# A change to a kernel

A Trainium2 kernel in raw Bass. Each change is traced through the code before it is run; then its result is given, and at the end why.

## The inputs

From the reference program:

~~~python
kernel_name = 'mk_seq_preln_d2_jaxref_r8_9f4d85'
~~~

The reference program's inputs, by name, type and shape:

~~~text
L0_attn_hidden_states: float32 [1, 1024, 256]
L0_attn_Wq: float32 [256, 256]
L0_attn_Wk: float32 [256, 256]
L0_attn_Wv: float32 [256, 256]
L0_attn_Wo: float32 [256, 256]
L0_attn_gamma: float32 [16]
L0_attn_beta: float32 [16]
L0_ffn_router_weight: float32 [16, 256]
L0_ffn_e_bias: float32 [16]
L0_ffn_w_up: float32 [16, 256, 128]
L0_ffn_w_down: float32 [16, 128, 256]
L0_ffn_shared_up: float32 [256, 512]
L0_ffn_shared_down: float32 [512, 256]
L1_attn_wq_down: float32 [256, 192]
L1_attn_wq_nope: float32 [192, 2048]
L1_attn_wq_rope: float32 [192, 1024]
L1_attn_wkv_down: float32 [256, 64]
L1_attn_wv_up: float32 [64, 3072]
L1_attn_wk_nope: float32 [64, 2048]
L1_attn_wk_rope: float32 [64, 1024]
L1_attn_wo: float32 [3072, 256]
L1_ffn_gate_w: float32 [704, 256]
L1_ffn_up_w: float32 [704, 256]
L1_ffn_down_w: float32 [256, 704]
L1_ffn_gate_s: float32 [704]
L1_ffn_up_s: float32 [704]
L1_ffn_down_s: float32 [256]
~~~

## The kernel

This version passes the check below. Parts that the changes do not touch are left out, as marked.

~~~python
import numpy as np
import concourse.bass as bass
from concourse import mybir
from contextlib import ExitStack
F32 = mybir.dt.float32
F32R = mybir.dt.float32r
BF16 = mybir.dt.bfloat16
ALU = mybir.AluOpType
ACT = mybir.ActivationFunctionType
AX = mybir.AxisListType
P = 128
T = 1024
NT = T // P
D = 256
NC = D // P
EPS = 1e-5
H0, D0 = 16, 16
SLOTS = 8
NSH = 4
NR = 16
NE = NSH + NR
# ... lines 22 to 24 left out
DN, DR = 128, 64
QR, KVR = 192, 64
DV = DN + DR
SCALE = 1.0 / float(DN + DR) ** 0.5
# ... lines 29 to 32 left out
def build(nc, x, consts, wqkv, wo0, wr, up, down, wd, wqn, wkn, wqr, wkr, wv, wo1, rope, gu, gsus, dnw, ds, out,
          stop_after=99, dbg=None):
    ctx = ExitStack()
    with ctx:
# ... lines 37 to 41 left out
        X, XN, XTH, XTL = place(0, ("X", [P, NT, D], F32), ("XN", [P, NT, D], F32),
                                ("XTH", [P, NC, T], F32R), ("XTL", [P, NC, T], F32R))
        (IDF, IDB, MASKB, CST, STAT, MV, VE, RSTD, HALF, ROPE, WRR, WRH, WRL, RT, CMB, GSUS, DS) = place(
            32, ("IDF", [P, P], F32), ("IDB", [P, P], BF16), ("MASKB", [P, P], BF16), ("CST", [P, 208], F32),
            ("STAT", [P, NT, 6], F32), ("MV", [P, NT, 2], F32), ("VE", [P, 64], F32), ("RSTD", [P, 64], F32),
            ("HALF", [P, 64], F32), ("ROPE", [P, 2, NT, DR], F32), ("WRR", [P, NC, NR], F32),
            ("WRH", [P, NC, NR], F32R), ("WRL", [P, NC, NR], F32R), ("RT", [P, 8, P], F32),
            ("CMB", [P, NT, NE], F32), ("GSUS", [P, 2, NF], F32), ("DS", [P, D], F32))
        Y, SQ, WC, WS, BETAC, BH, BL, ONE = place(
            48, ("Y", [P, NT, 2, H0, D0], F32), ("SQ", [P, 2, 2 * H0, D0], F32), ("WC", [P, NC, 2 * D], F32),
            ("WS", [P, NC * 2 * H0 + 1], F32), ("BETAC", [1, 2, D0], F32), ("BH", [1, 2 * D], F32R),
# ... lines 53 to 56 left out
        SLT, VA = place(108, ("SLT", [P, 2, NT, H0, SLOTS, D0], BF16), ("VA", [P, NT, H0, D0 + 1], F32))
        VS, SD = place(181, ("VS", [P, NT, 2, H0], F32), ("SD", [P, NT, 2, H0], F32))
        AT, VR = place(181, ("AT", [P, 2, 2304], F32), ("VR", [P, 2, NT, D0 + 1], F32))
        (OT4,) = place(16, ("OT4", [P, H0 // 4, T], F32))
        STK = place(88, ("STK", [P, 2, 2, T], BF16))[0]
        (OT0,) = place(108, ("OT0", [P, NC, T], F32))
        UP, DOWN = place(48, ("UP", [P, NE, NC, MI], F32), ("DOWN", [P, NE, D], F32))
# ... lines 64 to 86 left out
        PS = ctx.enter_context(nc.psum_tensor("PS", [P, 8, 512], F32))
        made = {}
        def sem(name):
            if name not in made:
                made[name] = ctx.enter_context(nc.semaphore(name))
            return made[name]
        loads = {}
        def mm3(o, left, right, start=True, stop=True):
            (lh, ll), (rh, rl) = left, right
            nc.tensor.matmul(o, lh, rh, start=start, stop=False)
            nc.tensor.matmul(o, lh, rl, start=False, stop=False)
            return nc.tensor.matmul(o, ll, rh, start=False, stop=stop)
        def f(ap):
            return ap.bitcast(F32)
# ... lines 101 to 114 stand in the diff
                g = slice(2 * j, 2 * j + 2)
                nc.gpsimd.tensor_scalar(VE[:, g], MV[:, g, 1], 1.0, EPS, ALU.mult, ALU.add).then_inc(sem(f"ln{k}_ve"), 1)
                pool.wait_ge(sem(f"ln{k}_ve"), j + 1)
# ... lines 118 to 127 stand in the diff
            pe.wait_ge(sem(f"ln{k}_xn"), 2 * j + 2)
            if j >= 2:
                pe.wait_ge(sem(f"ln{k}_lo"), j - 1)
            bank = PS[:, banks[j % 2], :].rearrange("p (c t) -> p c t", c=NC)
            for i in range(2):
                for c in range(NC):
                    last = nc.tensor.transpose(bank[:, c, i * P:(i + 1) * P],
                                               XN[:, 2 * j + i, c * P:(c + 1) * P], IDF[:, :])
            last.then_inc(sem(f"ln{k}_tr"), 1)
        def ln_act(act, k, banks):
            for j in range(NT // 2):
# ... lines 139 to 151 stand in the diff
            pool.wait_ge(sem(name), value)
            pool.sem_inc(sem("pool_waited"), 1)
        def tile(tt):
            return slice(tt * P, (tt + 1) * P)
        def qk_bank(tt):
            return PS[:, 2 + tt % 6, :]
        BASE = [0, 1, 3, 6]
        NB = 4
        OPS, SPB = 4, (6, 7)
        LN_BANKS = (0, 1)
        def l0_scores(pe, h, p, g):
            for j in range(g + 1):
                n = BASE[g] + j
                if not (isinstance(h, int) and 10 * h + n < NB):
# ... lines 166 to 171 left out
        def l0_stack(pe, h, qk):
            if not (isinstance(h, int) and 2 * h + qk == 0):
                pe.wait_ge(sem("l0_stke"), 2 * h + qk)
            for tt in range(NT):
                last = nc.tensor.matmul(PS[:, SPB[tt // 4], (tt % 4) * P:(tt % 4 + 1) * P],
                                        SLT[:, qk, tt, bass.ds(h, 1), :, :].rearrange("p o s d -> p (o s d)"),
                                        IDB[:, :], start=True, stop=True)
            last.then_inc(sem("l0_stk"), 1)
        def l0_av(pe, h, p, g):
# ... lines 181 to 183 left out
            if not (isinstance(h, int) and h == 0 and g < 2):
                pe.wait_ge(sem("l0_oev"), 4 * h + g - 1)
            at = AT[:, g % 2, 0:2048].rearrange("p (s t) -> p s t", s=8)
            o = PS[0:D0 + 1, OPS + g % 2, 0:256]
# ... lines 188 to 222 left out
        def dve_stack_out(dve, h, p, qk):
            dve.wait_ge(sem("l0_stk"), 2 * h + qk + 1)
            if not (isinstance(h, int) and h < 2):
# ... lines 226 to 228 left out
        def dve_values(dve, h, p):
            if not (isinstance(h, int) and h < 2):
                dve.wait_ge(sem("l0_av"), 4 * (h - 1))
            nc.vector.tensor_copy(VR[:, p], VA[:, :, bass.ds(h, 1), :].rearrange("p t o e -> p t (o e)"))\
                .then_inc(sem("l0_vr"), 1)
        def dve_out(dve, h, r, g):
            dve.wait_ge(sem("l0_av"), 4 * h + g + 1)
            dst = OT4[32 * r:32 * r + D0 + 1, :, :].rearrange("p q t -> p (q t)")
            nc.vector.tensor_copy(dst[:, bass.ds((h - r) * (T // 4) + 256 * g, 256)], PS[0:D0 + 1, OPS + g % 2, 0:256])\
# ... lines 238 to 250 left out
        def loop_heads4(eng, one):
            one(0, 0, first=True)
            with eng.Fori(0, (H0 - 4) // 4) as i:
# ... lines 254 to 256 left out
            one(H0 - 3, 1)
            one(H0 - 2, 2)
            one(H0 - 1, 3, final=True)
        def loop_heads(eng, one):
            one(0, 0, first=True)
            with eng.Fori(0, H0 // 2 - 1) as i:
                one(2 * i + 1, 1)
                one(2 * i + 2, 0)
            one(H0 - 1, 1, final=True)
        def moe_split(pool, e, p):
            if not (isinstance(e, int) and e < 2):
                pool_wait(pool, "m_up", 2 * e - 2)
            src = UP[:, bass.ds(e, 1), :, :].rearrange("p o c i -> p (o c) i")
            nc.gpsimd.tensor_copy(UPH[:, p], src).then_inc(sem("m_hi"), 1)
            pool_wait(pool, "m_hi", 2 * e + 1)
            nc.gpsimd.tensor_tensor(UPL[:, p], src, f(UPH[:, p]), ALU.subtract).then_inc(sem("m_split"), 1)
            if not (isinstance(e, int) and e < 2):
                pool_wait(pool, "m_dn", 4 * e - 4)
            src = DOWN[:, bass.ds(e, 1), :].rearrange("p o d -> p (o d)")
            nc.gpsimd.tensor_copy(DNH[:, p], src).then_inc(sem("m_hi"), 1)
            pool_wait(pool, "m_hi", 2 * e + 2)
            nc.gpsimd.tensor_tensor(DNL[:, p], src, f(DNH[:, p]), ALU.subtract).then_inc(sem("m_dsplit"), 1)
        def moe_up(pe, e, p):
            pe.wait_ge(sem("m_split"), e + 1)
            for n in range(2):
                if not (isinstance(e, int) and e < 2):
                    pe.wait_ge(sem("m_relu"), 2 * (e - 2) + n + 1)
                for c in range(NC):
                    last = mm3(PS[:, 2 * p + n, :], (UPH[:, p, c, :], UPL[:, p, c, :]),
                               xt(c, slice(512 * n, 512 * n + 512)), start=(c == 0), stop=(c == NC - 1))
                last.then_inc(sem("m_up"), 1)
        def moe_down(pe, e, p):
            for b in range(4):
# ... lines 290 to 293 left out
                if not (isinstance(e, int) and e < 1):
                    pe.wait_ge(sem("m_acc"), 8 * (e - 1) + 2 * b + 2)
                for i in range(2):
                    last = mm3(PS[:, 4 + b, 256 * i:256 * i + 256], (AH[:, p, tile(2 * b + i)], AL[:, p, tile(2 * b + i)]),
                               (DNH[:, p, :], DNL[:, p, :]))
                last.then_inc(sem("m_dn"), 1)
        def moe_act(act, e, p):
            for n in range(2):
                act.wait_ge(sem("m_up"), 2 * e + n + 1)
                if not (isinstance(e, int) and e < 1):
                    act.wait_ge(sem("m_al"), 2 * e - 1 + n)
                nc.scalar.activation(RELU[:, n, :], PS[:, 2 * p + n, :], ACT.Relu).then_inc(sem("m_relu"), 1)
                act.wait_ge(sem("m_relu"), 2 * e + n + 1)
                if not (isinstance(e, int) and e < 2):
                    act.wait_ge(sem("m_dn"), 4 * e - 4)
                nc.scalar.activation(AH[:, p, 512 * n:512 * n + 512], RELU[:, n, :], ACT.Square).then_inc(sem("m_ah"), 1)
                act.wait_ge(sem("m_ah"), 2 * e + n + 1)
                nc.scalar.activation(RELU[:, n, :], RELU[:, n, :], ACT.Square).then_inc(sem("m_sq"), 1)
        def moe_lo(dve, e, p):
            for n in range(2):
# ... lines 314 to 330 stand in the diff
            pe.wait_ge(sem("ld_prod"), 64)
            for half in range(2):
                for m, (r0, r1) in enumerate(((0, P), (P, QR))):
                    bank = 2 * m + half
                    for i in range(8):
                        last = nc.tensor.matmul(PS[0:r1 - r0, bank, 64 * i:64 * i + 64], WQN[:, 8 * half + i, r0:r1],
                                                WKN[:, 8 * half + i, :], start=True, stop=True)
                last.then_inc(sem("p_wn"), 1)
            pe.wait_ge(sem("m_acc"), 8 * NE)
# ... lines 340 to 346 left out
        def l1_products_out(act):
            for half in range(2):
                act.wait_ge(sem("p_wn"), half + 1)
                cols = slice(H1 * DR + 512 * half, H1 * DR + 512 * half + 512)
                nc.scalar.copy(WRN[:, 0, cols], PS[:, half, :]).then_inc(sem("wn"), 1)
                nc.scalar.copy(WRN[0:QR - P, 1, cols], PS[0:QR - P, 2 + half, :]).then_inc(sem("wn"), 1)
# ... lines 353 to 356 left out
        LN2_BANKS = (6, 7)
        def l1_latents(pe):
# ... lines 359 to 361 left out
            for n in range(2):
                pe.wait_ge(sem("ln2_lo"), 2 * n + 2)
                for m in range(2):
                    for c in range(NC):
                        last = mm3(PS[:, 2 * m + n, :], (WDH[:, c, tile(m)], WDL[:, c, tile(m)]),
                                   xt(c, slice(512 * n, 512 * n + 512)), start=(c == 0), stop=(c == NC - 1))
                    last.then_inc(sem("lat"), 1)
            for tt in range(NT):
                for c in range(NC):
                    last = mm3(PS[:, 4, tt * KVR:(tt + 1) * KVR], xt(c, tile(tt)),
# ... lines 372 to 394 left out
        def l1_rotate(dve, tt):
            co = ROPE[:, 0, tt, :].unsqueeze(1).to_broadcast([P, H1, DR])
            h = DR // 2
            for name, banks, buf, ready in (("q_rot", (0, 2), TQ, 3 * tt + 1), ("k_rot", (4, 6), TK, 3 * tt + 3)):
# ... lines 399 to 401 left out
                src = PS[:, banks[0]:banks[1], :].rearrange("p b (h d) -> p (b h) d", d=DR)
                a, b = (buf[:, i, :].rearrange("p (h d) -> p h d", d=DR) for i in range(2))
                nc.vector.tensor_tensor(a, src, co, ALU.mult).then_inc(sem(name), 1)
                for j in range(2):
                    si = ROPE[:, 1, tt, j * h:(j + 1) * h].unsqueeze(1).to_broadcast([P, H1, h])
                    nc.vector.tensor_tensor(b[:, :, j * h:(j + 1) * h], src[:, :, (1 - j) * h:(2 - j) * h], si,
                                            ALU.mult).then_inc(sem(name), 1)
        def l1_sums(pool, tt):
# ... lines 410 to 414 left out
            for e, cols in ((0, slice(0, DR)), (1, slice(2 * P - DR, 2 * P))):
                nc.gpsimd.tensor_tensor(dst[:, :, cols], a[:, :, e], b[:, :, e], ALU.add).then_inc(sem("q_sum"), 1)
# ... lines 417 to 419 left out
            nc.gpsimd.tensor_tensor(KTOK[:, tt % 2, :], TK[:, 0, :], TK[:, 1, :], ALU.add).then_inc(sem("k_sum"), 1)
# ... lines 421 to 426 left out
        def l1_transpose(pe, tt):
            pe.wait_ge(sem("q_sum"), 2 * tt + 2)
            pe.wait_ge(sem("q_un"), tt + 1)
            for g in range(6):
# ... lines 431 to 436 left out
                for i in range(4):
                    col = (4 * (g % 4) + i) * P
                    last = nc.tensor.transpose(PS[:, 6 + g % 2, i * P:(i + 1) * P], src[:, tt % 2, col:col + P], IDF[:, :])
                last.then_inc(sem("q_tr" if g < 4 else "k_tr"), 1)
        def l1_transposed(act, tt):
            for g in range(6):
                act.wait_ge(sem("q_tr" if g < 4 else "k_tr"), 4 * tt + g + 1 if g < 4 else 2 * tt + g - 3)
                dst = (QT if g < 4 else KT)[:, 4 * (g % 4):4 * (g % 4) + 4, tile(tt)]
                nc.scalar.activation(dst, PS[:, 6 + g % 2, :].rearrange("p (h t) -> p h t", h=4), ACT.Copy,
                                     scale=SCALE if g < 4 else 1.0).then_inc(sem("qk_t"), 1)
# ... lines 447 to 455 left out
        def back(h, n, k, total):
            if n - k >= 0:
                return h, n - k
            return None if isinstance(h, int) and h == 0 else (h - 1, n - k + total)
# ... lines 460 to 490 left out
        def a_transpose(pe, h, i):
            pe.wait_ge(sem("a_p"), 8 * h + i + 1)
            tt, w = ORDER[i], p_view(i)
            for b in range(1 + tt // 4):
# ... lines 495 to 497 left out
                for sb in range(4 * b, min(tt + 1, 4 * b + 4)):
                    last = nc.tensor.transpose(PS[:, PT_BANKS + n % 2, tile(sb % 4)], w[:, tile(sb)], IDF[:, :])
# ... lines 500 to 529 left out
        def ring_rows(p):
            return slice(0, DR) if p == 0 else slice(DR, P)
        def key_rows(h, p):
            return KT[ring_rows(p), :, :].rearrange("p q t -> p (q t)")[:, bass.ds((h - p) * (T // 2), T)]
        def a_hi(act, h, p, what):
            if not (isinstance(h, int) and h < 2):
                act.wait_ge(sem("a_s"), 8 * (h - 1))
            if what == 0:
                nc.scalar.copy(QH[:, p, :], QT[:, bass.ds(h, 1), :].rearrange("p o t -> p (o t)"))\
# ... lines 539 to 543 left out
        def a_lo(pool, h, p):
            r = ring_rows(p)
            pool_wait(pool, "a_hi", 2 * h + 1)
            nc.gpsimd.tensor_tensor(QL[:, p, :], QT[:, bass.ds(h, 1), :].rearrange("p o t -> p (o t)"),
                                    f(QH[:, p, :]), ALU.subtract).then_inc(sem("a_lo"), 1)
            pool.wait_ge(sem("a_hi"), 2 * h + 2)
            pool_wait(pool, "a_lo", 2 * h + 1)
            nc.gpsimd.tensor_tensor(KL[r, p, :], key_rows(h, p), f(KH[r, p, :]), ALU.subtract).then_inc(sem("a_lo"), 1)
            pool_wait(pool, "a_lo", 2 * h + 2)
        def a_exp(act, h, i):
# ... lines 554 to 556 left out
            col = bass.ds(8 * h + ORDER[i], 1)
            nc.scalar.activation(p_view(i), s_view(i), ACT.Exp, bias=NM[:, col], accum_out=LS[:, col])\
# ... lines 559 to 566 left out
        def a_max(dve, h, i):
            dve.wait_ge(sem("a_s"), 8 * h + i + 1)
            nc.vector.tensor_reduce(NM[:, bass.ds(8 * h + ORDER[i], 1)], s_view(i), axis=AX.X, op=ALU.max, negate=True)\
                .then_inc(sem("a_m"), 1)
        def a_out(dve, h, i, p):
            dve.wait_ge(sem("a_o"), 8 * h + i + 1)
            c = ORDER[i] * P + p * KVR
            nc.vector.tensor_copy(QT[:, bass.ds(h - p, 1), c:c + KVR].rearrange("p o d -> p (o d)"),
# ... lines 575 to 582 left out
        def a_weights_sum(dve, h):
            dve.wait_ge(sem("a_p"), 8 * h + 8)
            nc.vector.reciprocal(RL[:, bass.ds(8 * h, NT)], LS[:, bass.ds(8 * h, NT)]).then_inc(sem("a_rl"), 1)
        def a_normalise(pool, h, p):
            pool_wait(pool, "a_rl", h + 1)
            pool_wait(pool, "a_n", 8 * h + 8)
            o = QT[:, bass.ds(h - p, 1), :].rearrange("p o (t d) -> p (o t) d", d=P)[:, :, p * KVR:(p + 1) * KVR]
            nc.gpsimd.tensor_tensor(o, o, RL[:, bass.ds(8 * h, NT)].unsqueeze(2).to_broadcast([P, NT, KVR]),
                                    ALU.mult).then_inc(sem("a_on"), 1)
        def o1_banks(tt):
            return (0, 1) if tt % 2 == 0 else (4, 5)
        def o1_transpose(pe, tt):
# ... lines 595 to 597 left out
            for q in range(H1 // 2):
                last = nc.tensor.transpose(PS[:, o1_banks(tt)[q // 4], tile(q % 4)],
                                           QT[:, 2 * q, tile(tt)], IDF[:, :])
                if q % 4 == 3:
                    last.then_inc(sem("o1_tr"), 1)
        def o1_project(pe, tt):
            pe.wait_ge(sem("o1_ta"), tt + 1)
            pe.wait_ge(sem("o1_td"), tt + 1)
            if tt >= 2:
                pe.wait_ge(sem("x3"), tt - 1)
# ... lines 608 to 619 left out
        LN3_BANKS = (6, 7)
        def ff_split(pool, k):
# ... lines 622 to 625 left out
            nc.gpsimd.tensor_tensor(GUL[:, k % 2], GU[:, k], f(GUH[:, k % 2]), ALU.subtract).then_inc(sem("ff_w"), 1)
        def ff_up(pe, k):
# ... lines 628 to 630 left out
            for j in range(2):
                for n in range(2):
                    if k == 0:
                        pe.wait_ge(sem("ln3_lo"), 2 * n + 2)
                    for c in range(NC):
                        last = mm3(PS[:, 4 * (k % 2) + 2 * j + n, :],
                                   (GUH[:, k % 2, NC * j + c, :], GUL[:, k % 2, NC * j + c, :]),
                                   xt(c, slice(512 * n, 512 * n + 512)), start=(c == 0), stop=(c == NC - 1))
# ... lines 639 to 641 left out
            return PS[:, b:b + 2, :].rearrange("p b n -> p (b n)")
        def ff_act(act, k):
            act.wait_ge(sem("ff_gu"), k + 1)
            if k >= 2:
                act.wait_ge(sem("ff_h"), k - 1)
            nc.scalar.activation(EX[:, k % 2, :], gu_banks(k, 0), ACT.Silu, scale=GSUS[:, 0, k:k + 1])\
                .then_inc(sem("ff_ex"), 1)
        def ff_gate(dve, k):
# ... lines 650 to 667 stand in the diff
            hi = RT[:, 4, 0:64].rearrange("p (g a) -> p g a", a=2)
            lo = RT[:, 4, 64:128].rearrange("p (g a) -> p g a", a=2)
            V.tensor_tensor(hi, s4[:, :, :, 0], s4[:, :, :, 1], ALU.max)
            step(V.tensor_tensor(lo, s4[:, :, :, 0], s4[:, :, :, 1], ALU.min))
            t1, t2, t3, gs = (RT[:, 5, 32 * k:32 * k + 32] for k in range(4))
            V.tensor_tensor(t1, hi[:, :, 0], hi[:, :, 1], ALU.max)
            V.tensor_tensor(t2, hi[:, :, 0], hi[:, :, 1], ALU.min)
            step(V.tensor_tensor(t3, lo[:, :, 0], lo[:, :, 1], ALU.max))
            step(V.tensor_tensor(t2, t2, t3, ALU.max))
            step(V.tensor_tensor(gs, t1, t2, ALU.add))
            g3 = gs.rearrange("p (t g) -> p t g", g=NGRP)
            other = g3.unsqueeze(2).to_broadcast([P, NT, NGRP, NGRP])
            own = g3.unsqueeze(3).to_broadcast([P, NT, NGRP, NGRP])
            gt = RT[:, 6, :].rearrange("p (t g o) -> p t g o", t=NT, g=NGRP)
            eq = RT[:, 7, :].rearrange("p (t g o) -> p t g o", t=NT, g=NGRP)
            V.tensor_tensor(gt, other, own, ALU.is_gt)
            step(V.tensor_tensor(eq, other, own, ALU.is_equal))
            tri = LTRI.unsqueeze(1).to_broadcast([P, NT, NR])
            step(V.tensor_tensor(RT[:, 7, :].rearrange("p (t e) -> p t e", t=NT),
                                 RT[:, 7, :].rearrange("p (t e) -> p t e", t=NT), tri, ALU.mult))
            step(V.tensor_tensor(RT[:, 6, :], RT[:, 6, :], RT[:, 7, :], ALU.add))
            step(V.reduce_sum(t1, RT[:, 6, :].rearrange("p (g o) -> p g o", o=NGRP), axis=AX.X))
            step(V.tensor_scalar(t1, t1, 1.5, None, ALU.is_lt))
            step(V.tensor_tensor(RT[:, 3, :].rearrange("p (g o) -> p g o", o=4),
                                 RT[:, 2, :].rearrange("p (g o) -> p g o", o=4),
                                 t1.unsqueeze(2).to_broadcast([P, 32, 4]), ALU.mult))
            key = KEY.unsqueeze(1).to_broadcast([P, NT, NR])
            m = RT[:, 4, 0:NT]
            sel = [r3(6), r3(7)]
            for n in range(2):
                step(V.reduce_max(m, ms, axis=AX.X))
                step(V.tensor_tensor(sel[n], ms, m.unsqueeze(2).to_broadcast([P, NT, NR]), ALU.is_equal))
                step(V.tensor_tensor(sel[n], sel[n], key, ALU.mult))
                step(V.reduce_max(m, sel[n], axis=AX.X))
                step(V.tensor_tensor(sel[n], sel[n], m.unsqueeze(2).to_broadcast([P, NT, NR]), ALU.is_equal))
                if n == 0:
                    step(V.scalar_tensor_tensor(out=ms, in0=sel[0], scalar=NEG, in1=ms, op0=ALU.mult, op1=ALU.add))
            step(V.tensor_tensor(sel[0], sel[0], sel[1], ALU.add))
            step(V.tensor_tensor(sc, sc, sel[0], ALU.mult))
            step(V.reduce_sum(m, sc, axis=AX.X))
            step(V.tensor_scalar(m, m, 1e-20, None, ALU.add))
            step(V.reciprocal(m, m))
            step(V.tensor_tensor(CMB[:, :, NSH:NE], sc, m.unsqueeze(2).to_broadcast([P, NT, NR]), ALU.mult))
        @block.sync
        def _(sp):
            def load(name, dst, src):
                sp.dma_start(dst, src).then_inc(sem("ld_" + name), 16)
            for j in range(2):
                load("x", X[:, 4 * j:4 * j + 4, :], x.rearrange("(t p) d -> p t d", p=P)[:, 4 * j:4 * j + 4, :])
# ... lines 717 to 721 left out
            load("ds", DS[:], ds)
# ... lines 723 to 726 left out
            sp.wait_ge(sem("x1"), NT)
# ... lines 728 to 737 left out
            for tt in range(NT):
                sp.wait_ge(sem("y"), tt + 1)
                sp.dma_start(out[tile(tt), :], XN[:, tt, :]).then_inc(sem("stored"), 16)
            sp.wait_ge(sem("stored"), 16 * NT)
        @block.gpsimd
        def _(pool):
            nc.gpsimd.memset(HALF[:], -0.5).then_inc(sem("half"), 1)
            nc.gpsimd.memset(IDF[:], 0.0).then_inc(sem("cst0"), 1)
            nc.gpsimd.memset(IDB[:], 0.0).then_inc(sem("cst0"), 1)
            nc.gpsimd.memset(MASKB[:], 0.0).then_inc(sem("cst0"), 1)
            nc.gpsimd.memset(VA[:, :, :, D0:D0 + 1], 1.0).then_inc(sem("ones"), 1)
            nc.gpsimd.memset(f(ONE[:]), 1.0).then_inc(sem("one"), 1)
            nc.gpsimd.memset(CMB[:, :, 0:NSH], 1.0).then_inc(sem("ones"), 1)
            pool.wait_ge(sem("cst0"), 3)
            for m in (IDF, IDB):
# ... lines 753 to 759 left out
            for g in range(4):
                pool.wait_ge(sem("l0_p1"), 2 * g + 2)
                for qk in range(2):
                    z = Y[:, 2 * g:2 * g + 2, qk]
                    nc.gpsimd.tensor_tensor(z, z, SLT[:, qk, 2 * g:2 * g + 2, :, 0, :], ALU.subtract)\
# ... lines 765 to 769 left out
            pool.wait_ge(sem("x1"), NT)
            moe_split(pool, 0, 0)
            moe_split(pool, 1, 1)
            with pool.Fori(1, NE // 2) as i:
                moe_split(pool, 2 * i, 0)
                moe_split(pool, 2 * i + 1, 1)
            pool.wait_ge(sem("m_dsplit"), NE)
# ... lines 777 to 795 left out
        def _(act):
# ... lines 797 to 801 left out
            nc.scalar.copy(BH[:], BETAC[:].unsqueeze(1).to_broadcast([1, H0, 2, D0])).then_inc(sem("beta_hi"), 1)
            act.wait_ge(sem("ld_wr"), 16)
            nc.scalar.copy(WRH[:], WRR[:]).then_inc(sem("wr_hi"), 1)
            ln_act(act, 0, LN_BANKS)
            for tt in range(NT):
# ... lines 807 to 809 left out
                nc.scalar.activation(SQ[:, tt % 2], qk_bank(tt).rearrange("p (n d) -> p n d", d=D0), ACT.Square)\
                    .then_inc(sem("l0_csq"), 1)
                nc.scalar.copy(VA[:, tt, :, 0:D0], PS[:, tt % 2, 0:D].rearrange("p (h d) -> p h d", h=H0))\
                    .then_inc(sem("l0_v"), 1)
                if tt % 2:
                    r = slice(tt - 1, tt + 1)
                    act.wait_ge(sem("l0_vs"), tt + 1)
                    nc.scalar.activation(SD[:, r, 0, :], VS[:, r, 0, :], ACT.Sqrt, scale=1.0).then_inc(sem("l0_sd"), 1)
                    nc.scalar.activation(SD[:, r, 1, :], VS[:, r, 1, :], ACT.Sqrt, scale=1.0 / D0)\
# ... lines 819 to 822 left out
                    nc.scalar.copy(SLT[:, qk, 2 * g:2 * g + 2, :, 0, :], Y[:, 2 * g:2 * g + 2, qk]).then_inc(sem("l0_p1"), 1)
            for g in range(4):
                act.wait_ge(sem("l0_r1"), 2 * g + 2)
                for qk, s in ((0, 1), (1, 3)):
                    nc.scalar.copy(SLT[:, qk, 2 * g:2 * g + 2, :, s, :], Y[:, 2 * g:2 * g + 2, qk]).then_inc(sem("l0_p2"), 1)
            loop_heads4(act, lambda h, r, first=False, **kw: act_head(act, h, r % 2, first))
            for j in range(4):
                act.wait_ge(sem("l0_ot"), j + 1)
                bank = PS[:, 6 + j % 2, :].rearrange("p (c t) -> p c t", c=NC)
# ... lines 832 to 838 stand in the diff
                moe_act(act, 2 * i, 0)
                moe_act(act, 2 * i + 1, 1)
            act.wait_ge(sem("ld_wd"), 16)
            nc.scalar.copy(WDH[:], WDR[:]).then_inc(sem("wd_hi"), 1)
            l1_products_out(act)
            ln_act(act, 2, LN2_BANKS)
            for n in range(2):
                act.wait_ge(sem("lat"), 2 * n + 1)
# ... lines 847 to 869 left out
            ln_act(act, 3, LN3_BANKS)
# ... lines 871 to 874 left out
        def _(dve):
            def x_loaded(tt):
# ... lines 877 to 880 left out
            wc = WC[:].rearrange("p c (n d) -> p c n d", d=D0)
            ws = WS[:, 0:NC * 2 * H0].rearrange("p (c n) -> p c n", c=NC)
            nc.vector.tensor_tensor(wc, WQR[:, :, 0:2 * D].rearrange("p c (n d) -> p c n d", d=D0),
                                    GAMMA.unsqueeze(1).unsqueeze(1).to_broadcast([P, NC, 2 * H0, D0]), ALU.mult)\
                .then_inc(sem("wc"), 1)
            nc.vector.reduce_sum(WS[0:1, NC * 2 * H0:NC * 2 * H0 + 1], BETA[0:1, :], axis=AX.X).then_inc(sem("betac"), 1)
            dve.wait_ge(sem("wc"), 1)
            nc.vector.reduce_sum(ws, wc, axis=AX.X).then_inc(sem("wc"), 1)
            dve.wait_ge(sem("betac"), 1)
            for q in range(2):
                nc.vector.scalar_tensor_tensor(
                    out=BETAC[:, q, :], in0=WS[0:1, NC * 2 * H0:NC * 2 * H0 + 1].to_broadcast([1, D0]),
                    scalar=-1.0 / D0, in1=BETA[0:1, :], op0=ALU.mult, op1=ALU.add).then_inc(sem("betac"), 1)
# ... lines 894 to 901 stand in the diff
                .then_inc(sem("wq_lo"), 1)
            dve.wait_ge(sem("beta_hi"), 1)
            nc.vector.tensor_tensor(BL[:].rearrange("p (h q d) -> p h q d", q=2, d=D0),
                                    BETAC[:].unsqueeze(1).to_broadcast([1, H0, 2, D0]),
                                    f(BH[:]).rearrange("p (h q d) -> p h q d", q=2, d=D0), ALU.subtract)\
# ... lines 907 to 913 stand in the diff
                    nc.vector.reduce_sum(VS[:, tt], SQ[:, tt % 2], axis=AX.X).then_inc(sem("l0_vr0"), 1)
                    dve.wait_ge(sem("l0_vr0"), tt + 1)
                    nc.vector.tensor_tensor(VS[:, tt], VS[:, tt], CST[:, 80:112].rearrange("p (q h) -> p q h", q=2),
                                            ALU.add).then_inc(sem("l0_vs"), 1)
                r = slice(2 * j, 2 * j + 2)
                dve.wait_ge(sem("l0_sd"), 2 * j + 2)
                nc.vector.reciprocal(SD[:, r], SD[:, r]).then_inc(sem("l0_rs"), 1)
                dve.wait_ge(sem("l0_rs"), j + 1)
                for tt in (2 * j, 2 * j + 1):
                    nc.vector.tensor_tensor(Y[:, tt].rearrange("p q h d -> p (q h) d"),
                                            qk_bank(tt).rearrange("p (n d) -> p n d", d=D0),
                                            SD[:, tt].rearrange("p q h -> p (q h)").unsqueeze(2)
                                            .to_broadcast([P, 2 * H0, D0]), ALU.mult).then_inc(sem("l0_z"), 1)
            for g in range(4):
                r = slice(2 * g, 2 * g + 2)
                dve.wait_ge(sem("l0_p2"), 2 * g + 2)
                nc.vector.tensor_tensor(SLT[:, 0, r, :, 2, :], Y[:, r, 0], SLT[:, 0, r, :, 1, :], ALU.subtract)\
                    .then_inc(sem("l0_p3"), 1)
                nc.vector.tensor_tensor(SLT[:, 1, r, :, 6, :], Y[:, r, 1], SLT[:, 1, r, :, 3, :], ALU.subtract)\
# ... lines 933 to 936 left out
                nc.vector.tensor_copy(th(k[:, :, :, 1:3]), th(k[:, :, :, 0:1]).to_broadcast([P, 32, 2, D0]))
                nc.vector.tensor_copy(th(k[:, :, :, 4:6]), th(k[:, :, :, 3:4]).to_broadcast([P, 32, 2, D0]))
                nc.vector.tensor_copy(th(q[:, :, :, 6:8]), th(q[:, :, :, 0:2]))
                dve.wait_ge(sem("l0_p3"), 2 * g + 2)
                nc.vector.tensor_copy(th(k[:, :, :, 7:8]), th(k[:, :, :, 6:7]))
                nc.vector.tensor_copy(th(q[:, :, :, 3:6]), th(q[:, :, :, 0:3])).then_inc(sem("l0_slots"), 1)
            dve_stack_out(dve, 0, 0, 0)
            dve_stack_out(dve, 0, 0, 1)
# ... lines 945 to 982 stand in the diff
            dve.wait_ge(sem("ld_rope"), 16)
            for tt in range(NT):
                l1_rotate(dve, tt)
            dve.wait_ge(sem("k_hi"), 1)
            nc.vector.tensor_tensor(KL[P - KVR:P, 0, :], LT[P - KVR:P, 1, :], f(KH[P - KVR:P, 0, :]), ALU.subtract)\
                .then_inc(sem("k_lo"), 1)
            dve.wait_ge(sem("k_hi"), 2)
            nc.vector.tensor_tensor(KL[0:KVR, 1, :], PB[0:KVR, 0, :], f(KH[0:KVR, 1, :]), ALU.subtract)\
                .then_inc(sem("k_lo"), 1)
            def one(h, p, first=False, final=False):
                for i in range(NT):
                    dve_unit(dve, h, p, i)
                    if i == 2 and not first:
                        a_weights_sum(dve, h - 1)
            loop_heads(dve, one)
            for i in range(NT - 3, NT):
                a_group_out(dve, H1 - 1, i, 0)
                a_out(dve, H1 - 1, i - 1, 1)
# ... lines 1001 to 1014 stand in the diff
            for tt in range(NT):
                dve.wait_ge(sem("ff_y"), tt + 1)
                nc.vector.tensor_tensor(XN[:, tt], PS[:, tt, 0:D], DS[:], ALU.mult).then_inc(sem("y_ds"), 1)
                dve.wait_ge(sem("y_ds"), tt + 1)
                nc.vector.tensor_tensor(XN[:, tt], XN[:, tt], X[:, tt], ALU.add).then_inc(sem("y"), 1)
        @block.tensor
        def _(pe):
            pe.wait_ge(sem("ident"), 3)
            for j in range(4):
                ln_pe(pe, 0, LN_BANKS, j)
# ... lines 1025 to 1027 left out
            for tt in range(NT):
# ... lines 1029 to 1033 left out
                for c in range(NC):
                    mm3(qk_bank(tt), xt(c, tile(tt)), (WQH[:, c, 0:2 * D], WQL[:, c, 0:2 * D]), start=(c == 0),
# ... lines 1036 to 1039 left out
                for c in range(NC):
                    last = mm3(PS[:, tt % 2, 0:D], xt(c, tile(tt)), (WQH[:, c, 2 * D:], WQL[:, c, 2 * D:]),
# ... lines 1042 to 1050 left out
            l0_av(pe, H0 - 1, 1, 3)
            pe.wait_ge(sem("l0_oev"), 4 * H0)
            for tt in range(NT):
                if tt >= 4:
                    pe.wait_ge(sem("l0_on"), tt - 3)
                for q in range(H0 // 4):
                    last = nc.tensor.transpose(PS[:, tt % 4, q * P:(q + 1) * P], OT4[:, q, tile(tt)], IDF[:, :])
                last.then_inc(sem("l0_tok"), 1)
            for j in range(4):
                pe.wait_ge(sem("l0_on"), 2 * j + 2)
                if j >= 2:
                    pe.wait_ge(sem("l0_oT"), j - 1)
                bank = PS[:, 6 + j % 2, :].rearrange("p (c t) -> p c t", c=NC)
                for i in range(2):
                    for c in range(NC):
                        last = nc.tensor.transpose(bank[:, c, i * P:(i + 1) * P],
                                                   XN[:, 2 * j + i, c * P:(c + 1) * P], IDF[:, :])
                last.then_inc(sem("l0_ot"), 1)
            pe.wait_ge(sem("ld_wo0"), 16)
            for tt in range(NT):
                pe.wait_ge(sem("l0_oT"), tt // 2 + 1)
                if tt >= 2:
                    pe.wait_ge(sem("x1"), tt - 1)
                for c in range(NC):
# ... lines 1075 to 1098 stand in the diff
                if j == 0:
                    pe.wait_ge(sem("w2"), 4)
                ln_pe(pe, 2, LN2_BANKS, j)
            l1_latents(pe)
            pe.wait_ge(sem("ld_wrn"), 32)
            pe.wait_ge(sem("wn0"), 1)
            for tt in range(NT):
                l1_project(pe, tt)
                if tt:
# ... lines 1108 to 1113 left out
                    pe_unit(pe, h, p, i)
            loop_heads(pe, one)
            for i in range(NT - 3, NT):
                a_transpose(pe, H1 - 1, i)
                a_values(pe, H1 - 1, i - 1)
            a_values(pe, H1 - 1, NT - 1)
            pe.wait_ge(sem("a_on"), H1)
            o1_transpose(pe, 0)
            for tt in range(NT):
                if tt + 1 < NT:
                    o1_transpose(pe, tt + 1)
                o1_project(pe, tt)
            for j in range(4):
                ln_pe(pe, 3, LN3_BANKS, j)
            for k in range(NF):
                ff_up(pe, k)
            pe.wait_ge(sem("ff_h"), NF)
            pe.wait_ge(sem("ld_dnw"), 16)
            for tt in range(NT):
                for k in range(NF):
                    last = nc.tensor.matmul(PS[:, tt, 0:D], HT[:, k, tile(tt)], DNW[:, k, :],
                                            start=(k == 0), stop=(k == NF - 1))
                last.then_inc(sem("ff_y"), 1)
def rope_tables():
    inv = 1.0 / (np.float32(10000.0) ** (np.arange(0, DR, 2, dtype=np.float32) / np.float32(DR)))
# ... lines 1139 to 1142 left out
def layout(i):
# ... lines 1144 to 1150 left out
    cst[:, 80:96], cst[:, 96:112] = EPS * D0, EPS * D0
# ... lines 1152 to 1156 left out
    up = np.concatenate([i["L0_ffn_shared_up"].reshape(D, NSH, MI).transpose(1, 0, 2), i["L0_ffn_w_up"]], 0)
    a["up"] = up.reshape(NE, NC, P, MI).transpose(2, 0, 1, 3)
    down = np.concatenate([i["L0_ffn_shared_down"].reshape(NSH, MI, D), i["L0_ffn_w_down"]], 0)
# ... lines 1160 to 1187 left out
    a["ds"] = np.broadcast_to(i["L1_ffn_down_s"], (P, D))
# ... lines 1189 to 1202 left out
~~~

## The check

Each version is built for the chip and then run in the instruction-level simulator with its race detector on. The run must end, and the outputs must be finite and agree with the reference within bounds. A version can fail by a data race, a semaphore race, a deadlock, NaN or inf, wrong values, a read of memory that it has not written, or a refusal by the build. The simulator fills memory that was never written with NaN and refuses most reads of bytes that still belong to an earlier tile.

## Change 1, to the kernel above

~~~diff
--- before.py
+++ after.py
@@ -101,14 +101,13 @@
         GAMMA, BETA = CST[:, 0:16], CST[:, 16:32]
         EBIAS, KEY, LTRI = CST[:, 32:48], CST[:, 48:64], CST[:, 64:80]
         block = ctx.enter_context(nc.Block())
-        def ln_dve_stats(dve, k, x_ready):
-            for tt in range(NT):
+        def ln_dve_stats(dve, k, x_ready, j):
+            for tt in (2 * j, 2 * j + 1):
                 x_ready(tt)
                 nc.vector.bn_stats(STAT[:, tt, :], X[:, tt, :]).then_inc(sem(f"ln{k}_stat"), 1)
-                if tt % 2:
-                    for t2 in (tt - 1, tt):
-                        dve.wait_ge(sem(f"ln{k}_stat"), t2 + 1)
-                        nc.vector.bn_aggr(MV[:, t2, :], STAT[:, t2, :]).then_inc(sem(f"ln{k}_var"), 1)
+            for tt in (2 * j, 2 * j + 1):
+                dve.wait_ge(sem(f"ln{k}_stat"), tt + 1)
+                nc.vector.bn_aggr(MV[:, tt, :], STAT[:, tt, :]).then_inc(sem(f"ln{k}_var"), 1)
         def ln_pool(pool, k):
             for j in range(NT // 2):
                 pool.wait_ge(sem(f"ln{k}_var"), 2 * j + 2)
@@ -118,10 +117,9 @@
                 if k == 0 and j == 0:
                     pool.wait_ge(sem("half"), 1)
                 nc.gpsimd.tensor_tensor(RSTD[:, g], VE[:, g], HALF[:, g], ALU.pow).then_inc(sem(f"ln{k}_rstd"), 1)
-        def ln_dve_norm(dve, k):
-            for tt in range(NT):
-                if tt % 2 == 0:
-                    dve.wait_ge(sem(f"ln{k}_rstd"), tt // 2 + 1)
+        def ln_dve_norm(dve, k, j):
+            dve.wait_ge(sem(f"ln{k}_rstd"), j + 1)
+            for tt in (2 * j, 2 * j + 1):
                 nc.vector.tensor_scalar(XN[:, tt, :], X[:, tt, :], MV[:, tt, 0:1], RSTD[:, tt:tt + 1],
                                         ALU.subtract, ALU.mult).then_inc(sem(f"ln{k}_xn"), 1)
         def ln_pe(pe, k, banks, j):
@@ -139,13 +137,20 @@
                 act.wait_ge(sem(f"ln{k}_tr"), j + 1)
                 bank = PS[:, banks[j % 2], :].rearrange("p (c t) -> p c t", c=NC)
                 nc.scalar.copy(XTH[:, :, 256 * j:256 * j + 256], bank).then_inc(sem(f"ln{k}_hi"), 1)
-        def ln_dve_lo(dve, k, banks):
-            for j in range(NT // 2):
-                dve.wait_ge(sem(f"ln{k}_hi"), j + 1)
-                bank = PS[:, banks[j % 2], :].rearrange("p (c t) -> p c t", c=NC)
-                cols = slice(256 * j, 256 * j + 256)
-                nc.vector.tensor_tensor(XTL[:, :, cols], bank, f(XTH[:, :, cols]), ALU.subtract)\
-                    .then_inc(sem(f"ln{k}_lo"), 1)
+        def ln_dve_lo(dve, k, banks, j):
+            dve.wait_ge(sem(f"ln{k}_hi"), j + 1)
+            bank = PS[:, banks[j % 2], :].rearrange("p (c t) -> p c t", c=NC)
+            cols = slice(256 * j, 256 * j + 256)
+            nc.vector.tensor_tensor(XTL[:, :, cols], bank, f(XTH[:, :, cols]), ALU.subtract)\
+                .then_inc(sem(f"ln{k}_lo"), 1)
+        def ln_dve(dve, k, banks, x_ready):
+            for j in range(NT // 2 + 2):
+                if j < NT // 2:
+                    ln_dve_stats(dve, k, x_ready, j)
+                if 1 <= j <= NT // 2:
+                    ln_dve_norm(dve, k, j - 1)
+                if j >= 2:
+                    ln_dve_lo(dve, k, banks, j - 2)
         def xt(c, cols):
             return XTH[:, c, cols], XTL[:, c, cols]
         def pool_wait(pool, name, value):
@@ -314,17 +319,19 @@
                 dve.wait_ge(sem("m_sq"), 2 * e + n + 1)
                 nc.vector.tensor_tensor(AL[:, p, 512 * n:512 * n + 512], RELU[:, n, :],
                                         f(AH[:, p, 512 * n:512 * n + 512]), ALU.subtract).then_inc(sem("m_al"), 1)
+        def moe_acc_bank(dve, e, b):
+            dve.wait_ge(sem("m_dn"), 4 * e + b + 1)
+            for i in range(2):
+                tt = 2 * b + i
+                if not (isinstance(e, int) and e < 1):
+                    dve.wait_ge(sem("m_acc"), 8 * (e - 1) + tt + 1)
+                nc.vector.scalar_tensor_tensor(
+                    out=X[:, tt, :], in0=PS[:, 4 + b, 256 * i:256 * i + 256],
+                    scalar=CMB[:, tt, bass.ds(e, 1)], in1=X[:, tt, :], op0=ALU.mult, op1=ALU.add)\
+                    .then_inc(sem("m_acc"), 1)
         def moe_acc(dve, e):
             for b in range(4):
-                dve.wait_ge(sem("m_dn"), 4 * e + b + 1)
-                for i in range(2):
-                    tt = 2 * b + i
-                    if not (isinstance(e, int) and e < 1):
-                        dve.wait_ge(sem("m_acc"), 8 * (e - 1) + tt + 1)
-                    nc.vector.scalar_tensor_tensor(
-                        out=X[:, tt, :], in0=PS[:, 4 + b, 256 * i:256 * i + 256],
-                        scalar=CMB[:, tt, bass.ds(e, 1)], in1=X[:, tt, :], op0=ALU.mult, op1=ALU.add)\
-                        .then_inc(sem("m_acc"), 1)
+                moe_acc_bank(dve, e, b)
         def grab(bank, n, rows=slice(0, P)):
             return PS[rows, bank, 0:n]
         def l1_products(pe):
@@ -650,18 +657,20 @@
             dve.wait_ge(sem("ff_ex"), k + 1)
             nc.vector.scalar_tensor_tensor(out=HT[:, k, :], in0=gu_banks(k, 1), scalar=GSUS[:, 1, k:k + 1],
                                            in1=EX[:, k % 2, :], op0=ALU.mult, op1=ALU.mult).then_inc(sem("ff_h"), 1)
-        def router(dve):
+        def router(dve, between):
             count = [0]
             def step(ins):
                 count[0] += 1
                 ins.then_inc(sem("rt"), 1)
+                if count[0] in between:
+                    between[count[0]]()
                 dve.wait_ge(sem("rt"), count[0])
             def r3(i):
                 return RT[:, i, :].rearrange("p (t e) -> p t e", t=NT)
-            ex, sc, s, ms = r3(0), r3(1), r3(2), r3(3)
+            sc, s, ms = r3(1), r3(2), r3(3)
             V = nc.vector
-            dve.wait_ge(sem("rt_exp"), 1)
-            step(V.tensor_scalar(sc, ex, 1.0, None, ALU.add))
+            dve.wait_ge(sem("rt_tok"), 1)
+            step(V.tensor_scalar(RT[:, 1, :], PS[:, 6, 0:P], 1.0, None, ALU.add))
             step(V.reciprocal(sc, sc))
             step(V.tensor_tensor(s, sc, EBIAS.unsqueeze(1).to_broadcast([P, NT, NR]), ALU.add))
             s4 = RT[:, 2, :].rearrange("p (g a b) -> p g a b", a=2, b=2)
@@ -832,7 +841,8 @@
                 nc.scalar.copy(OT0[:, :, 256 * j:256 * j + 256], bank).then_inc(sem("l0_oT"), 1)
             ln_act(act, 1, LN_BANKS)
             act.wait_ge(sem("logits"), 1)
-            nc.scalar.activation(RT[:, 0, :], PS[:, 4, 0:P], ACT.Exp, scale=-1.0).then_inc(sem("rt_exp"), 1)
+            nc.scalar.activation(RT[0:NR].rearrange("p a b -> p (a b)"), PS[0:NR, 4:6, :].rearrange("p b n -> p (b n)"),
+                                 ACT.Exp, scale=-1.0).then_inc(sem("rt_exp"), 1)
             moe_act(act, 0, 0)
             moe_act(act, 1, 1)
             with act.Fori(1, NE // 2) as i:
@@ -894,8 +904,10 @@
             dve.wait_ge(sem("wc"), 2)
             nc.vector.scalar_tensor_tensor(out=wc, in0=ws.unsqueeze(3).to_broadcast([P, NC, 2 * H0, D0]),
                                            scalar=-1.0 / D0, in1=wc, op0=ALU.mult, op1=ALU.add).then_inc(sem("wc"), 1)
-            ln_dve_stats(dve, 0, x_loaded)
-            ln_dve_norm(dve, 0)
+            for j in range(NT // 2):
+                ln_dve_stats(dve, 0, x_loaded, j)
+            for j in range(NT // 2):
+                ln_dve_norm(dve, 0, j)
             dve.wait_ge(sem("wq_hi"), 2)
             nc.vector.tensor_tensor(WQL[:, :, 0:2 * D], WC[:], f(WQH[:, :, 0:2 * D]), ALU.subtract).then_inc(sem("wq_lo"), 1)
             nc.vector.tensor_tensor(WQL[:, :, 2 * D:], WQR[:, :, 2 * D:], f(WQH[:, :, 2 * D:]), ALU.subtract)\
@@ -907,7 +919,8 @@
                 .then_inc(sem("beta_lo"), 1)
             dve.wait_ge(sem("wr_hi"), 1)
             nc.vector.tensor_tensor(WRL[:], WRR[:], f(WRH[:]), ALU.subtract).then_inc(sem("wr_lo"), 1)
-            ln_dve_lo(dve, 0, LN_BANKS)
+            for j in range(NT // 2):
+                ln_dve_lo(dve, 0, LN_BANKS, j)
             for j in range(4):
                 for tt in (2 * j, 2 * j + 1):
                     dve.wait_ge(sem("l0_csq"), tt + 1)
@@ -945,38 +958,45 @@
             dve_values(dve, 0, 0)
             loop_heads4(dve, lambda h, r, **kw: dve_head(dve, h, r, **kw))
             dve_out(dve, H0 - 1, 3, 3)
-            for tt in range(NT):
-                dve.wait_ge(sem("l0_tok"), tt + 1)
-                o = PS[:, tt % 4, :].rearrange("p (h e) -> p h e", h=H0)
-                z = RT[:, tt, 0:H0]
-                nc.vector.tensor_scalar(z, o[:, :, D0], EPS, None, ALU.add).then_inc(sem("l0_z1"), 1)
-                dve.wait_ge(sem("l0_z1"), tt + 1)
+            for b in range(2):
+                dve.wait_ge(sem("l0_tok"), 4 * b + 4)
+                o = PS[:, 0:4, :].rearrange("p b (h e) -> p b h e", h=H0)
+                z = RT[:, 4 * b:4 * b + 4, 0:H0]
+                nc.vector.tensor_scalar(z, o[:, :, :, D0], EPS, None, ALU.add).then_inc(sem("l0_z1"), 1)
+                dve.wait_ge(sem("l0_z1"), b + 1)
                 nc.vector.reciprocal(z, z).then_inc(sem("l0_z2"), 1)
-                dve.wait_ge(sem("l0_z2"), tt + 1)
-                nc.vector.tensor_tensor(XN[:, tt].rearrange("p (h d) -> p h d", h=H0), o[:, :, 0:D0],
-                                        z.unsqueeze(2).to_broadcast([P, H0, D0]), ALU.mult).then_inc(sem("l0_on"), 1)
-            for tt in range(NT):
+                dve.wait_ge(sem("l0_z2"), b + 1)
+                for i in range(4):
+                    nc.vector.tensor_tensor(XN[:, 4 * b + i].rearrange("p (h d) -> p h d", h=H0), o[:, i, :, 0:D0],
+                                            z[:, i].unsqueeze(2).to_broadcast([P, H0, D0]), ALU.mult)\
+                        .then_inc(sem("l0_on"), 1)
+            def x1(tt):
                 dve.wait_ge(sem("l0_wo"), tt + 1)
                 nc.vector.tensor_tensor(X[:, tt], PS[:, 4 + tt % 2, 0:D], X[:, tt], ALU.add).then_inc(sem("x1"), 1)
-            ln_dve_stats(dve, 1, lambda tt: dve.wait_ge(sem("x1"), tt + 1))
-            ln_dve_norm(dve, 1)
-            ln_dve_lo(dve, 1, LN_BANKS)
-            moe_lo(dve, 0, 0)
-            moe_lo(dve, 1, 1)
-            router(dve)
+                dve.wait_ge(sem("x1"), tt + 1)
+            ln_dve(dve, 1, LN_BANKS, x1)
+            between = {1: lambda: moe_lo(dve, 0, 0), 5: lambda: moe_lo(dve, 1, 1), 13: lambda: moe_lo(dve, 2, 0),
+                       21: lambda: moe_lo(dve, 3, 1)}
+            for e in range(NSH - 1):
+                for b in range(4):
+                    between[8 * e + 8 + b] = lambda e=e, b=b: moe_acc_bank(dve, e, b)
+            router(dve, between)
             dve.wait_ge(sem("ones"), 2)
-            moe_acc(dve, 0)
-            with dve.Fori(1, NE // 2) as i:
+            def experts(i):
                 moe_lo(dve, 2 * i, 0)
                 moe_acc(dve, 2 * i - 1)
                 moe_lo(dve, 2 * i + 1, 1)
                 moe_acc(dve, 2 * i)
-            moe_acc(dve, NE - 1)
-            ln_dve_stats(dve, 2, lambda tt: dve.wait_ge(sem("m_acc"), 8 * NE - NT + tt + 1))
-            ln_dve_norm(dve, 2)
+            experts(NSH // 2)
+            with dve.Fori(NSH // 2 + 1, NE // 2) as i:
+                experts(i)
             dve.wait_ge(sem("wd_hi"), 1)
             nc.vector.tensor_tensor(WDL[:], WDR[:], f(WDH[:]), ALU.subtract).then_inc(sem("wd_lo"), 1)
-            ln_dve_lo(dve, 2, LN2_BANKS)
+            def x2(tt):
+                if tt % 2 == 0:
+                    moe_acc_bank(dve, NE - 1, tt // 2)
+                dve.wait_ge(sem("m_acc"), 8 * NE - NT + tt + 1)
+            ln_dve(dve, 2, LN2_BANKS, x2)
             for n in range(2):
                 dve.wait_ge(sem("lat"), 2 * n + 2)
                 nc.vector.tensor_copy(LT[:, 1, 512 * n:512 * n + 512], PS[:, 2 + n, :]).then_inc(sem("lt"), 1)
@@ -1001,14 +1021,13 @@
             a_out(dve, H1 - 1, NT - 1, 1)
             a_weights_sum(dve, H1 - 1)
             o1_out(dve, 0, 1)
-            for tt in range(NT):
+            def x3(tt):
                 if tt + 1 < NT:
                     o1_out(dve, tt + 1, 1)
                 dve.wait_ge(sem("o1"), tt + 1)
                 nc.vector.tensor_tensor(X[:, tt], PS[:, 2 + tt % 2, 0:D], X[:, tt], ALU.add).then_inc(sem("x3"), 1)
-            ln_dve_stats(dve, 3, lambda tt: dve.wait_ge(sem("x3"), tt + 1))
-            ln_dve_norm(dve, 3)
-            ln_dve_lo(dve, 3, LN3_BANKS)
+                dve.wait_ge(sem("x3"), tt + 1)
+            ln_dve(dve, 3, LN3_BANKS, x3)
             dve.wait_ge(sem("ld_ds"), 16)
             for k in range(NF):
                 ff_gate(dve, k)
@@ -1075,24 +1094,35 @@
                     last = nc.tensor.matmul(PS[:, 4 + tt % 2, 0:D], OT0[:, c, tile(tt)], WO0[:, c, :],
                                             start=(c == 0), stop=(c == NC - 1))
                 last.then_inc(sem("l0_wo"), 1)
-            for j in range(4):
-                ln_pe(pe, 1, LN_BANKS, j)
+                if tt in (5, 7):
+                    ln_pe(pe, 1, LN_BANKS, (tt - 5) // 2)
+            ln_pe(pe, 1, LN_BANKS, 2)
+            ln_pe(pe, 1, LN_BANKS, 3)
             pe.wait_ge(sem("wr_lo"), 1)
-            for tt in range(NT):
-                pe.wait_ge(sem("ln1_lo"), tt // 2 + 1)
+            pe.wait_ge(sem("x1"), NT)
+            for n in range(2):
+                pe.wait_ge(sem("ln1_lo"), 2 * n + 2)
                 for c in range(NC):
-                    last = mm3(PS[:, 4, tt * NR:(tt + 1) * NR], xt(c, tile(tt)), (WRH[:, c, :], WRL[:, c, :]),
+                    last = mm3(PS[0:NR, 4 + n, :], (WRH[:, c, :], WRL[:, c, :]), xt(c, slice(512 * n, 512 * n + 512)),
                                start=(c == 0), stop=(c == NC - 1))
             last.then_inc(sem("logits"), 1)
             moe_up(pe, 0, 0)
+            pe.wait_ge(sem("rt_exp"), 1)
+            for tt in range(NT):
+                last = nc.tensor.transpose(PS[:, 6, tt * NR:(tt + 1) * NR], RT[0:NR, tt, :], IDF[0:NR, 0:NR])
+            last.then_inc(sem("rt_tok"), 1)
             moe_up(pe, 1, 1)
-            pe.wait_ge(sem("rt_exp"), 1)
+            pe.wait_ge(sem("rt"), 1)
             moe_down(pe, 0, 0)
-            with pe.Fori(1, NE // 2) as i:
+            def experts(i):
                 moe_up(pe, 2 * i, 0)
                 moe_down(pe, 2 * i - 1, 1)
                 moe_up(pe, 2 * i + 1, 1)
                 moe_down(pe, 2 * i, 0)
+            experts(1)
+            experts(NSH // 2)
+            with pe.Fori(NSH // 2 + 1, NE // 2) as i:
+                experts(i)
             moe_down(pe, NE - 1, 1)
             l1_products(pe)
             for j in range(4):
~~~

### Trace

1. The diff, in order.
 - `ln_dve_stats`, `ln_dve_norm` and `ln_dve_lo` take a pair index j. New `ln_dve` runs stats(j), norm(j-1), lo(j-2) for j = 0..5 (STAT, MV, XN, XTL, `ln{k}_*`).
 - `moe_acc_bank` is split from `moe_acc` (banks 4..7, X, CMB, `m_acc`).
 - `router` takes `between`, and its first step reads PS bank 6 after `rt_tok`.
 - ACT exp now covers RT[0:16] from banks 4:6.
 - LN0 calls are looped, in the old order.
 - `l0_tok` normalisation works on four tiles at once (banks 0..3, RT).
 - `x1` is folded into LN1. Experts 0..2 accumulate inside the router, and the `Fori` starts at 3.
 - WDL moves ahead, and the last expert's accumulation is folded into LN2 through `x2`.
 - `x3` is folded into LN3.
 - PE: LN1 transposes inside the wo loop, logits as [16, 512] in banks 4 and 5, transposes to bank 6, `experts` peeled twice.

2. `l0_tok`, b=0: DVE waits for 4 and reads banks 0..3. PE tile 4 waits `l0_on` >= 1, which the product reading bank 0 gives, and then writes bank 0 only; tile 7 waits for 4. b=1 waits for 8. z is [P, 4, 16] on both sides. The waits on `l0_z1` and `l0_z2` are 1 and 2, one increment per b. Closed by `pe.wait_ge(sem("l0_on"), tt - 3)`.

3. LN1. Could DVE and PE block each other? DVE iteration 1 does x1(2), x1(3), norm(0), giving `ln1_xn` = 2. PE wo tile 5 needs x1 >= 4 and is issued; `ln_pe(1, 0)` follows and needs xn 2. DVE iteration 2 does x1(4), x1(5) (wo 5 and 6, issued), norm(1), then lo(0), which needs hi 1 and so tr 1, issued after tile 5. PE tiles 6 and 7 need x1 5 and 6, both reached. `ln_pe(1, 1)` needs xn 4, reached. Iteration 3 needs wo 7 and 8, issued before it. `ln_pe(1, 2)` needs xn 6 and lo 1. No cycle. Bank 0 is free because PE has passed `l0_on` >= 8, and XN is free because all `l0_ot` transposes precede any wo matmul on PE.

4. Router input. Logits: lhsT [128, 16], rhs [128, 512], output 16 x 512 in bank 4+n, after `x1` = 8 freed banks 4 and 5. Exp writes [16, 1024], so RT[0:16, tt, :] holds tile tt. Each transpose gives [128, 16] at column 16*tt of bank 6, which `r3(1)` reads as (t, e). Bank 6's last reader, the OT0 copy, was awaited through `l0_oT` 4. `pe.wait_ge(sem("rt"), 1)` holds `moe_down(0)` off bank 6 until DVE has read it. Shapes and banks agree.

5. `between`. Counting `step` calls: 13 up to the masked scores, 6 for n=0 (19), 5 for n=1 (24), 6 more (30). The highest key is 27, so every entry runs. acc(0) is at 8..11, lo(2) at 13, acc(1) at 16..19, lo(3) at 21, acc(2) at 24..27. lo(2) overwrites AL parity 0 after acc(0) saw `m_dn` 4. PE reaches `moe_down(0)` after `rt` 1, and `moe_down(1)` needs `m_acc` 2..8, supplied at 8..11. Afterwards experts(2) takes acc 3 and 4, the Fori i=3..9 takes 5..18, and 19 is left to `x2`. All 20 are covered, on PE likewise.

6. Is CMB[:, :, 0:3] read before `dve.wait_ge(sem("ones"), 2)`? Yes. The memset precedes all of Pool's LN work, though, and DVE has waited for `ln1_rstd`. The Trainium skill (GPSIMD reference) has each core finish its share of one instruction before starting the next, and completion needs all eight cores. The later Pool increment therefore covers the memset; a small residual risk remains.

7. WDL now comes before acc(19). Its placement and the load of wd are in omitted lines, so nothing is concluded there.

8. LN2. DVE runs `ln_dve(dve, 2, LN2_BANKS, x2)`. Before it, acc 0..18 give `m_acc` = 152.
 - Iteration 0: x2(0) runs `moe_acc_bank(19, 0)`, m_acc = 154; stats(0).
 - Iteration 1: bank 1, 156; stats(1), norm(0).
 - Iteration 2: bank 2, 158; stats(2), norm(1), then lo(0): `dve.wait_ge(sem("ln2_hi"), 1)`.
 - Iteration 3 would run bank 3 and bring 160.

9. Who gives `ln2_hi` = 1? ACT in `ln_act(act, 2, LN2_BANKS)` after `act.wait_ge(sem("ln2_tr"), 1)`. `ln2_tr` comes from `ln_pe(pe, 2, LN2_BANKS, 0)`. On PE that call stands after `l1_products(pe)`, whose printed body holds `pe.wait_ge(sem("m_acc"), 8 * NE)`, that is 160. The only printed increments of `m_acc` are the accumulations, eight per expert. At DVE's wait the count is 158, and the last two increments stand behind that same wait. PE cannot pass, ACT cannot copy, DVE cannot continue.

10. Could the cycle be escaped? The old code accumulated all of expert 19 before LN2, so 160 was reached first; that order is gone. The PE queue does not let `ln_pe` overtake a wait, since the engine's reordering is limited to weight loads. The cycle depends on no timing.

11. LN3, briefly. At DVE iteration 2, x3(5) has called `o1_out(6)` and lo(0) then waits for `ln3_hi` 1. PE reaches `ln_pe(3, 0)` only after `o1_project(7)`, which waits `o1_td` >= 8, while `o1_out(7)` belongs to x3(6) in iteration 3. The body of `o1_out` is omitted, but this looks like a second cycle of the same kind.

12. Weighing: the router, LN1 and `l0_tok` changes hold, and the CMB read is a slight doubt. The LN2 cycle is certain on every schedule: DVE at `ln2_hi` >= 1 with `m_acc` at 158, PE at `m_acc` >= 160. The forecast is a deadlock around the last expert.

Verdict before the run: it deadlocks (chance of passing: 3 in 100).

### Result

The version deadlocked.

~~~text
DeadlockException: Deadlock detected!
simulate(): machine quiescent with 61 timeline(s) still parked — deadlock:
  core 0 I-1182: parked on SemWait { wait: SyncWait { sync_type: semaphore, id: 193, ant_name: Some("p_w2"), wait_mode: sem_ge_imm, wait_value: Some(1), wait_reg: None }, receive_overhead_ns: 8 }
  core 0 I-2768: parked on SemWait { wait: SyncWait { sync_type: semaphore, id: 196, ant_name: Some("ln2_hi"), wait_mode: sem_ge_imm, wait_value: Some(1), wait_reg: None }, receive_overhead_ns: 7 }
[cut]
~~~

## Trying a fix

Steps 8 and 9 found this: I-2768 is DVE at `ln2_hi` >= 1 with `m_acc` 158; I-1182 waits for `p_w2` >= 1, likely produced behind PE's wait for 160. `x2` must finish expert 19 before `lo(0)`. Step 11's `x3` likewise needs `o1_out(7)` before `lo(0)`.

~~~diff
--- before.py
+++ after.py
@@ -994,6 +994,6 @@
             nc.vector.tensor_tensor(WDL[:], WDR[:], f(WDH[:]), ALU.subtract).then_inc(sem("wd_lo"), 1)
             def x2(tt):
-                if tt % 2 == 0:
-                    moe_acc_bank(dve, NE - 1, tt // 2)
+                if tt < 4:
+                    moe_acc_bank(dve, NE - 1, tt)
                 dve.wait_ge(sem("m_acc"), 8 * NE - NT + tt + 1)
             ln_dve(dve, 2, LN2_BANKS, x2)
@@ -1023,9 +1023,11 @@
             o1_out(dve, 0, 1)
             def x3(tt):
-                if tt + 1 < NT:
+                if tt + 2 < NT:
                     o1_out(dve, tt + 1, 1)
                 dve.wait_ge(sem("o1"), tt + 1)
                 nc.vector.tensor_tensor(X[:, tt], PS[:, 2 + tt % 2, 0:D], X[:, tt], ALU.add).then_inc(sem("x3"), 1)
                 dve.wait_ge(sem("x3"), tt + 1)
+                if tt == NT - 3:
+                    o1_out(dve, NT - 1, 1)
             ln_dve(dve, 3, LN3_BANKS, x3)
             dve.wait_ge(sem("ld_ds"), 16)
~~~

`x2(0)` to `x2(3)` bring `m_acc` to 160 before DVE waits for `ln2_hi`, and each tile is complete before its stats. After `x3(5)`, `o1_out(7)` lets PE reach `o1_project(7)`, whose `x3` >= 6 also holds. Every `o1_out` still runs once and in order. The risks are the left-out waits of `o1_out` and memory shared with XN, which LN3 now writes earlier; neither looks likely to fail. Chance of passing: 85 in 100.

The patched version passed the check.

The run confirms that the patched order clears the LN2 wait and completes; the patched version was not run on a chip. Both hunks cure by order. Banks 2 and 3 of expert 19 now precede `norm(0)` as well, so a little of the interleaving is given up. The LN3 hunk was not tested alone and rests on the left-out body of `o1_out`.

## Why change 1 failed

The deciding rule comes from the code: an increment that stands behind a wait on its own queue cannot help to satisfy that wait. The PE wait for all of `m_acc` also stood in the earlier passing kernel, where `moe_acc(dve, NE - 1)` finished before LN2. A chip would hang too, since the cycle holds at any timing; the Trainium skill's hang guide names unsatisfiable semaphore waits as a cause of hangs.

The trace in hindsight. The forecast was right. Steps 8 and 9 decided it. The recount of expert banks and router steps (13, 19, 24, 30) holds. Step 6's doubt about CMB rests on Pool work that each core takes in order; the patched version passed with that read unchanged, which settles it for the simulator only. Step 7 was open for lack of printed lines; DVE parked at `ln2_hi`, so the earlier `wd_hi` wait was met. Step 11 rested on the left-out body of `o1_out`; its cycle was never run, since LN2 stops the failing version first and the patched version mends both places at once.

To carry over. When stages of a norm are interleaved with the producer of its input on one engine, compare each new wait with every total count that the answering engine demands first, and check that all increments that the waiting engine itself gives to that total precede the wait.
